# A change to a kernel

A Trainium2 kernel in raw Bass. Each change is traced through the code before it is run; then its result is given, and at the end why.

## The inputs

From the reference program:

~~~python
kernel_name = 'mk_prb_d1_jaxref_r4_b4c94a'
~~~

The reference program's inputs, by name, type and shape:

~~~text
L0_attn_x: float32 [4, 2048, 256]
L0_attn_Wq: float32 [256, 256]
L0_attn_bq: float32 [256]
L0_attn_Wk: float32 [256, 256]
L0_attn_bk: float32 [256]
L0_attn_Wv: float32 [256, 256]
L0_attn_bv: float32 [256]
L0_attn_Wp: float32 [256, 256]
L0_attn_bp: float32 [256]
L0_attn_bias_table: float32 [499, 16]
L0_attn_temperature: float32 [1]
L0_ffn_w1: float32 [1024, 256]
L0_ffn_b1: float32 [1024]
L0_ffn_w2: float32 [256, 1024]
L0_ffn_b2: float32 [256]
~~~

## The kernel

This version passes the check below. Parts that the changes do not touch are left out, as marked.

~~~python
from contextlib import ExitStack
import concourse.bass as bass
from concourse import mybir
ALU = mybir.AluOpType
ACT = mybir.ActivationFunctionType
AX = mybir.AxisListType
F32 = mybir.dt.float32
BF16 = mybir.dt.bfloat16
F16 = mybir.dt.float16
P = 128
BATCH, TOKENS, EMB = 4, 2048, 256
HEADS = 16
HDIM = EMB // HEADS
HIDDEN = 1024
TABLE = 499
EPS = 1e-5
KT = EMB // P
HT = HIDDEN // P
CHUNK = 512
TPC = CHUNK // P
CHUNKS = BATCH * TOKENS // CHUNK
CPB = TOKENS // CHUNK
NHEAD = BATCH * HEADS
QT = TOKENS // P
PARTS = 3
PAIRS = 6
SROWS = PAIRS * HDIM
MROWS = SROWS + PARTS
SLOTS = 3
VCOLS = 32
STEPS = QT
HALVES = 2
AHEAD = 4
FIRST_KEY = TOKENS - CHUNK
ORDER = "0m1m2v3"
WWIDE = CHUNK + 3 * P
REV = CHUNK + P - 2
DELTA = 1024
ITEMS = 2 * KT
LOW = 2.0 ** 11
X_SLOTS = 3
MADE = [("q", 0), ("q", 1), ("v", 0), ("v", 1), ("k", 0), ("k", 1)]
SPLIT = [i for i, (what, _) in enumerate(MADE) if what != "v"]
TURN_BANKS = (0, 1, 2)
ATT_BANK = 3
MAX_BANKS = (4, 6)
ALL_CHUNKS = QT * CPB
ALL_UNITS = QT * HALVES
ATT_STEP, PEAK_STEP = 3, STEPS - AHEAD + 2
ATT_AT, PEAK_AT = CPB * (ATT_STEP - 1), CPB * (PEAK_STEP - 1)
def place_of(chunk):
    return chunk + (chunk >= ATT_AT) + (chunk >= PEAK_AT)
ATT_PLACE, PEAK_PLACE, FIRST_PEAK_PLACE = ATT_AT, PEAK_AT + 1, -1 - CPB
CHUNK_AT = {place_of(c): c for c in range(-CPB, ALL_CHUNKS)}
def bank_at(place):
    return TURN_BANKS[place % 3]
def high_half(x):
    v = x.bitcast(BF16)
    return v[(slice(None),) * (len(v.shape) - 1) + (slice(1, None, 2),)]
def at_least(engine, sem, value):
    if isinstance(value, int) and value <= 0:
        return
    engine.wait_ge(sem, value)
def build(nc, x, wq, bq, wk, bk, wv, bv, wp, bp, table, temperature, w1, b1, w2, b2, out):
    with ExitStack() as ctx:
        def sb(name, shape, dt=F32):
            return ctx.enter_context(nc.sbuf_tensor(name, shape, dt))
        def sem(name):
            return ctx.enter_context(nc.semaphore(name))
        parts_dram = nc.dram_tensor("parts_dram", [2, PARTS, BATCH * EMB, TOKENS], BF16).ap()
        base_dram = nc.dram_tensor("base_dram", [BATCH * TOKENS, EMB], F32).ap()
        delta_dram = nc.dram_tensor("delta_dram", [2, HEADS, DELTA], F32).ap()
# ... lines 73 to 76 left out
        vo = sb("vo", [P, NHEAD, QT, HDIM])
# ... lines 78 to 85 left out
        alpha2_row = sb("alpha2_row", [P, EMB])
# ... lines 87 to 90 left out
        b2_row = sb("b2_row", [P, EMB])
# ... lines 92 to 103 left out
        hid = sb("hid", [P, HT, CHUNK])
        hid_low = sb("hid_low", [P, HT, CHUNK], BF16)
        qk_val = sb("qk_val", [P, 2, CHUNK])
        qk_rest = sb("qk_rest", [P, 2, CHUNK])
        qk_part = sb("qk_part", [P, 2, PARTS, CHUNK], BF16)
        base = sb("base", [P, TPC, EMB])
        stack_room = sb("stack_room", [P, 2, SLOTS, TOKENS], BF16)
        q_stack = stack_room[:, 0]
        k_stack = stack_room[:, 1]
        exps = sb("exps", [P, 2, TOKENS])
        v_ones = sb("v_ones", [P, QT, VCOLS])
        bias_max = xn[:].rearrange("p t c -> p (t c)")[:, 0:WWIDE]
        bias_exp = xt[:, 0]
        peaks = sb("peaks", [P, QT, CPB])
        peak = sb("peak", [P, QT])
        zeros = sb("zeros", [P, QT])
        neg_peak = sb("neg_peak", [P, 2, QT])
        peak_parts = sb("peak_parts", [P, P // QT, QT], BF16)
        peak_rows = sb("peak_rows", [PARTS * QT, P], BF16)
        att_t = xt_rest[:, 0]
        rden = sb("rden", [P, TPC, CPB])
        hid_rest = exps[:].rearrange("p a (b c) -> p (a b) c", c=CHUNK)
        w1_raw = exps[:, 0].rearrange("p (t c) -> p t c", t=HT)
        w2_raw = exps[:, 1].rearrange("p (t c) -> p t c", t=KT)
        signs = (k_stack[:, 0], k_stack[:, 1])
        negative = k_stack[:, 2]
        room = q_stack.rearrange("p s t -> p (s t)").bitcast(F32)
        table_in = room[:, 0:4 * HEADS].rearrange("p (t h) -> p t h", t=4)
        bp_row = room[:, EMB:2 * EMB]
        table_t = room[0:HEADS, 2 * EMB:2 * EMB + TABLE]
        delta = room[0:HEADS, DELTA:2 * DELTA]
        delta_rev = room[0:HEADS, 2 * DELTA:3 * DELTA]
        diag = base[:, 0:KT, 0:P]
        all_ones = base[:, KT, 0:P]
        o_in = (xn, base)
        o_t = (xt, xt_rest)
        base_in = x_in
        ps = ctx.enter_context(nc.psum_tensor("ps", [P, 8, CHUNK], F32))
        proj_loaded = sem("proj_loaded")
        w1_loaded = sem("w1_loaded")
        w_loaded = sem("w_loaded")
        consts = sem("consts")
        ident_ok = sem("ident_ok")
        setup_step = sem("setup_step")
        signs_ok = sem("signs_ok")
        alpha1_ok = sem("alpha1_ok")
        alpha2_turned = sem("alpha2_turned")
        sign_turned = sem("sign_turned")
        sign_copied = sem("sign_copied")
        table_turned = sem("table_turned")
        delta_ok = sem("delta_ok")
        delta_stored = sem("delta_stored")
        x_loaded = sem("x_loaded")
        ln_step = sem("ln_step")
        var_ok = sem("var_ok")
        std_ok = sem("std_ok")
        xn_ok = sem("xn_ok")
        xt_turned = sem("xt_turned")
        xt_ok = sem("xt_ok")
        xt_step = sem("xt_step")
# ... lines 164 to 170 left out
        y_ready = sem("y_ready")
        y_taken = [sem("y_taken0"), sem("y_taken1")]
        split_step = sem("split_step")
        part1_ok = sem("part1_ok")
# ... lines 175 to 204 left out
        o_turned = sem("o_turned")
        ot_ok = [sem("ot_ok0"), sem("ot_ok1")]
        proj_ready = sem("proj_ready")
        out_ok = sem("out_ok")
        out_stored = [sem("out_stored0"), sem("out_stored1")]
        x_rows = x.rearrange("b (g t p) c -> p (b g) t c", t=TPC, p=P)
        out_rows = out.rearrange("b (g t p) c -> p (b g) t c", t=TPC, p=P)
        base_rows = base_dram.rearrange("(g t p) c -> p g t c", t=TPC, p=P)
        PROJ_LOADS, LOADS = 7, 7
        SIGN_GROUPS = HT * KT // TPC
        block = ctx.enter_context(nc.Block())
        @block.sync
        def _(sp):
            def row(v):
                return bass.AP(tensor=v.tensor, offset=v.offset, ap=[[0, P], [1, v.shape[0]]])
            def weight(w):
                return w.rearrange("(t p) c -> p t c", p=P)
            sp.dma_start(x_in[:, 0], x_rows[:, 0]).then_inc(x_loaded, 16)
            sp.dma_start(wq_sb[:], weight(wq)).then_inc(proj_loaded, 16)
            sp.dma_start(scale[:, :], row(temperature)).then_inc(proj_loaded, 16)
            sp.dma_start(bq_col[:, :], bq.rearrange("(t p) -> p t", p=P),
                         allow_slow_non_contiguous=True).then_inc(proj_loaded, 16)
            sp.dma_start(bk_col[:, :], bk.rearrange("(t p) -> p t", p=P),
                         allow_slow_non_contiguous=True).then_inc(proj_loaded, 16)
            sp.dma_start(bv_row[:, :], row(bv)).then_inc(proj_loaded, 16)
            sp.dma_start(wv_sb[:], weight(wv)).then_inc(proj_loaded, 16)
            sp.dma_start(wk_sb[:], weight(wk)).then_inc(proj_loaded, 16)
            sp.dma_start(w1_raw, w1.rearrange("(t p) c -> p t c", p=P)).then_inc(w1_loaded, 16)
            sp.dma_start(table_in[:, 0:3], table[0:3 * P, :].rearrange("(t p) h -> p t h", p=P)).then_inc(w_loaded, 16)
            sp.dma_start(table_in[0:TABLE - 3 * P, 3], table[3 * P:TABLE, :]).then_inc(w_loaded, 16)
            sp.dma_start(b1_col[:, :], b1.rearrange("(t p) -> p t", p=P),
                         allow_slow_non_contiguous=True).then_inc(w_loaded, 16)
            sp.dma_start(b2_row[:, :], row(b2)).then_inc(w_loaded, 16)
            sp.dma_start(bp_row[:, :], row(bp)).then_inc(w_loaded, 16)
            sp.dma_start(w2_raw, w2.rearrange("(t p) c -> p t c", p=P)).then_inc(w_loaded, 16)
            sp.dma_start(wproj[:], weight(wp)).then_inc(w_loaded, 16)
            def load_x(c):
                sp.wait_ge(x_loaded, 16 * c)
                sp.dma_start(x_in[:, bass.ds(c % X_SLOTS, 1)], x_rows[:, bass.ds(c, 1)]).then_inc(x_loaded, 16)
            def store_parts(c):
                rows = (c // CPB) * EMB
                cols = (c % CPB) * CHUNK
                for i in range(ITEMS):
                    sp.wait_ge(split_ok, ITEMS * c + i + 1)
                    dst = parts_dram[i // KT, :, bass.ds(rows + (i % KT) * P, P), bass.ds(cols, CHUNK)]
                    sp.dma_start(dst.rearrange("a r c -> r a c"), qk_part[:, i % 2]).then_inc(part_stored[i % 2], 16)
            def store_base(c):
                sp.wait_ge(base_ok, c + 1)
                sp.dma_start(base_rows[:, bass.ds(c, 1)], base[:]).then_inc(base_stored, 16)
            load_x(1)
            load_x(2)
            store_parts(0)
            sp.wait_ge(delta_ok, 1)
            sp.dma_start(delta_dram[0], delta).then_inc(delta_stored, 16)
            sp.dma_start(delta_dram[1], delta_rev).then_inc(delta_stored, 16)
            with sp.Fori(1, CHUNKS - 2) as c:
                store_parts(c)
                store_base(c - 1)
                load_x(c + 2)
            for c in range(CHUNKS - 2, CHUNKS):
                store_parts(c)
                store_base(c - 1)
            store_base(CHUNKS - 1)
            for i in range(2):
                sp.wait_ge(part_stored[i], 16 * 2 * CHUNKS)
            sp.wait_ge(base_stored, 16 * CHUNKS)
            sp.wait_ge(delta_stored, 2 * 16)
            def load_stack(n):
                slot = n % SLOTS
                at_least(sp, stack_loaded, 16 * 12 * n)
                at = 0
                for a in range(PARTS):
# ... lines 277 to 283 left out
                    at += k * HDIM
            def toeplitz(which, n, width):
                r = delta_dram[which, bass.ds(n % HEADS, 1), 0:width]
                return bass.AP(tensor=r.tensor, offset=r.offset, ap=[[1, P], [1, width]])
            def load_bias_max(n):
                if not isinstance(n, int) or n > 0:
                    sp.wait_ge(unit_done, ALL_UNITS * (n - 1) + 4 * HALVES)
                sp.dma_start(bias_max[:, :], toeplitz(0, n, WWIDE)).then_inc(bias_max_loaded, 16)
            def load_bias_exp(n):
                at_least(sp, scores_biased, 4 * n)
                sp.dma_start(bias_exp[:, :], toeplitz(1, n, CHUNK)).then_inc(bias_exp_loaded, 16)
            def load_peak(n):
                sp.wait_ge(peak_copied, n + 1)
                dst = q_stack[SROWS:MROWS, bass.ds(n % SLOTS, 1), :].rearrange("a s (t p) -> a (s t) p", p=P)
                sp.dma_start(dst, peak_rows[:, :]).then_inc(peak_loaded, 16)
# ... lines 299 to 302 left out
            load_peak(0)
            def head_loads(n, stack=True, peaks_too=True):
                if stack:
                    at_least(sp, scores_ready, ALL_CHUNKS * n)
                    load_stack(n + 2)
                load_bias_exp(n)
                if stack:
                    load_bias_max(n + 2)
                if peaks_too:
                    load_peak(n + 1)
# ... lines 313 to 317 left out
            def load_base(g, j):
                sp.dma_start(base_in[:, j], base_rows[:, bass.ds(g, 1)]).then_inc(base_loaded[j], 16)
            def store_out(g, j):
                sp.wait_ge(out_ok, g + 1)
                sp.dma_start(out_rows[:, bass.ds(g, 1)], base_in[:, j]).then_inc(out_stored[j], 16)
# ... lines 323 to 334 left out
        def _(pe):
            def turn_x(c):
                pe.wait_ge(xn_ok, c + 1)
                for k in range(KT):
                    at_least(pe, xt_ok, KT * c - KT + k + 1)
                    for t in range(TPC):
                        last = pe.transpose(ps[:, k, t * P:(t + 1) * P], xn[:, t, k * P:(k + 1) * P], ident[:, :])
                    last.then_inc(xt_turned, 1)
            def qkv(c, items=range(len(MADE))):
                if items[0] == 0:
                    pe.wait_ge(xt_ok, KT * (c + 1))
                for i in items:
# ... lines 347 to 363 left out
                    last.then_inc(qkv_ready, 1)
            def hidden(c, tiles):
                if tiles[0] == 0:
                    pe.wait_ge(xt_parts_ok, KT * (c + 1))
                for m in tiles:
                    i = len(MADE) + m
                    if m < 4:
                        pe.wait_ge(qkv_taken, 6 * c + i - 3)
                    else:
                        pe.wait_ge(h_taken, HT * c + m - 3)
                    for k in range(KT):
                        cols = slice(m * P, (m + 1) * P)
                        pe.matmul(ps[:, 2 + i % 4, :], sign1[:, k, cols], xt_high[:, k, :],
                                  start=(k == 0), stop=False)
                        last = pe.matmul(ps[:, 2 + i % 4, :], sign1_low[:, k, cols], xt_low[:, k, :],
                                         start=False, stop=(k == KT - 1))
                    last.then_inc(h_ready, 1)
            def ffn_out(c):
                for j in range(2):
                    pe.wait_ge(y_taken[j], c + 1)
                    for t in range(2):
                        tile = 2 * j + t
                        cols = slice(tile * P, (tile + 1) * P)
                        for m in range(HT):
                            if tile == 0:
                                pe.wait_ge(hid_parts_ok, HT * c + m + 1)
                            parts = (high_half(hid[:, m, cols]), high_half(hid_rest[:, m, cols]), hid_low[:, m, cols])
                            for a, h in enumerate(parts):
                                last = pe.matmul(ps[:, 6 + j, t * EMB:(t + 1) * EMB], h, sign2[:, m, :],
                                                 start=(m == 0 and a == 0), stop=(m == HT - 1 and a == PARTS - 1))
                    last.then_inc(y_ready, 1)
            def turn_signs(which, groups):
                pe.wait_ge(signs_ok, which + 1)
                for g in groups:
                    if g >= 2:
                        pe.wait_ge(sign_copied, SIGN_GROUPS * which + g - 1)
                    for j in range(TPC):
                        if not which:
                            k, t = g % KT, (g // KT) * TPC + j
                            at = (t * KT + k) * P
# ... lines 404 to 408 left out
                    last.then_inc(sign_turned, 1)
            def with_signs(c, which):
                if c > 0:
                    pe.wait_ge(xt_ok, KT * (c + 1))
                    turn_signs(which, range(2))
                    qkv(c, range(2))
                else:
                    qkv(c, range(2))
                    turn_signs(which, range(2))
                    qkv(c, range(2, 4))
                turn_signs(which, range(2, SIGN_GROUPS))
                qkv(c, range(4 if c == 0 else 2, len(MADE)))
                pe.wait_ge(sign_copied, SIGN_GROUPS * (which + 1))
            first, second = range(HT // 2), range(HT // 2, HT)
            pe.wait_ge(ident_ok, 2)
            turn_x(0)
            pe.wait_ge(proj_loaded, 16 * PROJ_LOADS)
            with_signs(0, 0)
            pe.wait_ge(w_loaded, 16 * LOADS)
            for t in range(4):
                rows = P if t < 3 else TABLE - 3 * P
                last = pe.transpose(ps[0:HEADS, 7, t * P:t * P + rows], table_in[0:rows, t, :], ident[0:rows, 0:rows])
            last.then_inc(table_turned, 1)
            hidden(0, first)
            turn_x(1)
            hidden(0, second)
            with_signs(1, 1)
            pe.wait_ge(alpha2_turned, 1)
            for k in range(KT):
                last = pe.matmul(ps[:, 6, k * P:(k + 1) * P], all_ones, diag[:, k], start=True, stop=True)
            last.then_inc(alpha2_turned, 1)
            ffn_out(0)
            hidden(1, first)
            turn_x(2)
            hidden(1, second)
            def chunk(c):
                qkv(c)
                ffn_out(c - 1)
                hidden(c, first)
                turn_x(c + 1)
                hidden(c, second)
            with pe.Fori(2, CHUNKS - 1) as c:
                chunk(c)
            qkv(CHUNKS - 1)
            ffn_out(CHUNKS - 2)
            hidden(CHUNKS - 1, range(HT))
            ffn_out(CHUNKS - 1)
            for j in range(2):
                pe.wait_ge(y_taken[j], CHUNKS + 1)
            pe.wait_ge(ones_ok, 3)
            def bank_free(n, place):
                before = place - 3
                first, final = (isinstance(n, int) and n == k for k in (0, NHEAD - 1))
                if before == ATT_PLACE and not first:
                    pe.wait_ge(att_ok, n)
                elif before == PEAK_PLACE and not final:
                    pe.wait_ge(peak_copied, n + 2)
                elif before == FIRST_PEAK_PLACE and first:
                    pe.wait_ge(peak_copied, 1)
                else:
                    if before in (ATT_PLACE, PEAK_PLACE):
                        before -= 3
                    if before >= -CPB:
                        pe.wait_ge(exp_done, ALL_CHUNKS * n + CPB + CHUNK_AT[before] + 1)
            def unit(n, s, half):
                if s == 0 and half == 0:
                    pe.wait_ge(stack_loaded, 16 * 12 * (n + 1))
                at_least(pe, unit_done, ALL_UNITS * n + HALVES * s + half - 1)
                for j in range(2):
                    at = (2 * half + j) * CHUNK
                    last = pe.matmul(ps[:, MAX_BANKS[half] + j, :],
                                     q_stack[0:SROWS, bass.ds(n % SLOTS, 1), s * P:(s + 1) * P],
                                     k_stack[0:SROWS, bass.ds(n % SLOTS, 1), at:at + CHUNK], start=True, stop=True)
                last.then_inc(unit_ready, 1)
            def turn_peak(n, body, place):
                pe.wait_ge(peak_split, n + 1)
                bank_free(body, place)
                pe.transpose(ps[:, bank_at(place), :].bitcast(BF16)[:, 0:P],
                             peak_parts[:].rearrange("p a t -> p (a t)"), ident16[:, :]).then_inc(peak_turned, 1)
            def turn_att(n):
                pe.wait_ge(att_copied, n + 1)
                if isinstance(n, int) and n == NHEAD - 1:
                    pe.wait_ge(exp_done, ALL_CHUNKS * NHEAD)
                    pe.wait_ge(att_ok, n)
                else:
                    bank_free(n + 1, ATT_PLACE)
                for t in range(TPC):
                    last = pe.transpose(ps[:, bank_at(ATT_PLACE), t * P:(t + 1) * P], att_t[:, t * P:(t + 1) * P],
                                        ident[:, :])
                last.then_inc(att_turned, 1)
            def scores(n, kt, c, body, chunk):
                if kt == 0 and c == 0:
                    pe.wait_ge(peak_loaded, 16 * (n + 1))
                bank_free(body, place_of(chunk))
                pe.matmul(ps[:, bank_at(place_of(chunk)), :],
                          k_stack[0:MROWS, bass.ds(n % SLOTS, 1), kt * P:(kt + 1) * P],
                          q_stack[0:MROWS, bass.ds(n % SLOTS, 1), c * CHUNK:(c + 1) * CHUNK],
                          start=True, stop=True).then_inc(scores_ready, 1)
            def times_v(n, kt):
                pe.wait_ge(exp_done, ALL_CHUNKS * n + CPB * (kt + 1))
                if kt % 8 == 0:
                    pe.wait_ge(v_copied, 2 * n + kt // 8 + 1)
                if kt == 0:
                    at_least(pe, att_copied, n)
                for c in range(CPB):
                    last = pe.matmul(ps[c * VCOLS:(c + 1) * VCOLS, ATT_BANK, :], v_ones[:, kt, :],
                                     exps[:, kt % 2, c * CHUNK:(c + 1) * CHUNK], start=(kt == 0), stop=(kt == QT - 1))
                last.then_inc(pv_done, 1)
            def head(n, first=False, ahead2=True, ahead1=True, more=True):
                for kt in range(1, STEPS + 1):
                    if kt == ATT_STEP and not first:
# ... lines 520 to 552 left out
            turn_att(NHEAD - 1)
            pe.wait_ge(att_ok, NHEAD)
            def turn_o(g, i):
                pe.wait_ge(o_copied, g + 1)
                for k in range(KT):
                    at_least(pe, ot_ok[k], g - 1)
                    for t in range(TPC):
                        last = pe.transpose(ps[:, 2 * i + k, t * P:(t + 1) * P], o_in[i][:, t, k * P:(k + 1) * P],
                                            ident[:, :])
                    last.then_inc(o_turned, 1)
            def project(g, i):
                for k in range(KT):
                    pe.wait_ge(ot_ok[k], g + 1)
                at_least(pe, out_ok, g - 1)
                for j in range(2):
                    for t in range(2):
                        for k in range(KT):
                            tile = 2 * j + t
                            last = pe.matmul(ps[:, 4 + 2 * i + j, t * EMB:(t + 1) * EMB],
                                             o_t[i][:, k, tile * P:(tile + 1) * P],
                                             wproj[:, k, :], start=(k == 0), stop=(k == KT - 1))
                    last.then_inc(proj_ready, 1)
            def pair(r, more=True):
                turn_o(2 * r + 1, 1)
                project(2 * r, 0)
                if more:
                    turn_o(2 * r + 2, 0)
                project(2 * r + 1, 1)
# ... lines 581 to 586 left out
        def _(act):
            def turned_signs(which, groups=range(SIGN_GROUPS)):
                for g in groups:
                    act.wait_ge(sign_turned, SIGN_GROUPS * which + g + 1)
                    src = ps[:, g % 2, :].bitcast(BF16)[:, 0:CHUNK]
                    k, t = g % KT, (g // KT) * TPC
                    if not which:
                        cols = slice(t * P, (t + TPC) * P)
                        act.activation(sign1_low[:, k, cols], src, ACT.Copy, scale=1.0 / LOW)
                        dst = sign1[:, k, cols]
                    else:
                        dst = sign2[:, t:t + TPC, k * P:(k + 1) * P]
                        src = src.rearrange("p (t c) -> p t c", t=TPC)
                    act.activation(dst, src, ACT.Copy).then_inc(sign_copied, 1)
            def root(c):
                act.wait_ge(var_ok, c + 1)
                act.activation(std[:, :], moments[:, :, 1], ACT.Sqrt, bias=eps_col[:, 0:1]).then_inc(std_ok, 1)
            def take_xt(c):
                at_least(act, qkv_ready, 6 * c)
                at_least(act, xt_parts_ok, KT * c)
                for k in range(KT):
                    act.wait_ge(xt_turned, KT * c + k + 1)
                    act.activation(xt[:, k, :], ps[:, k, :], ACT.Copy).then_inc(xt_ok, 1)
            def gelus(c, tiles):
                if tiles[0] == 0:
                    at_least(act, y_ready, 2 * c)
                for m in tiles:
                    act.wait_ge(h_ready, HT * c + m + 1)
                    act.activation(hid[:, m, :], ps[:, 2 + (len(MADE) + m) % 4, :], ACT.Gelu,
                                   bias=b1_col[:, m:m + 1], scale=alpha1[:, m:m + 1]).then_inc(h_taken, 1)
            def parts_qk(c, items=range(ITEMS)):
                for i in items:
                    at, s = ITEMS * c + i, i % 2
                    act.wait_ge(qkv_taken, 6 * c + SPLIT[i] + 1)
                    at_least(act, part_stored[s], 16 * (2 * c + i // 2))
                    act.activation(qk_part[:, s, 0, :], qk_val[:, s, :], ACT.Copy).then_inc(part1_ok, 1)
                    act.wait_ge(rest_ok, at + 1)
                    act.activation(qk_part[:, s, 1, :], qk_rest[:, s, :], ACT.Copy).then_inc(part2_ok, 1)
            def hidden(c):
                root(c + 1)
                gelus(c, range(HT // 2))
                take_xt(c + 1)
                gelus(c, range(HT // 2, HT))
            def chunk(c):
                parts_qk(c)
                hidden(c)
            root(0)
            take_xt(0)
            turned_signs(0, range(2))
            parts_qk(0, range(1))
            turned_signs(0, range(2, SIGN_GROUPS))
            parts_qk(0, range(1, ITEMS))
            act.wait_ge(alpha1_ok, 1)
            act.wait_ge(w_loaded, 16 * LOADS)
            hidden(0)
            turned_signs(1)
            chunk(1)
            with act.Fori(2, CHUNKS - 1) as c:
                chunk(c)
            parts_qk(CHUNKS - 1)
            gelus(CHUNKS - 1, range(HT))
            def exp(n, kt):
                at_least(act, pv_done, QT * n + kt - 1)
                for c in range(CPB):
                    act.wait_ge(scores_ready, ALL_CHUNKS * n + CPB * kt + c + 1)
                    if c == 0 and kt >= QT - 4:
                        act.wait_ge(scores_biased, 4 * n + kt - (QT - 4) + 1)
                    place = place_of(CPB * (kt - 1) + c)
                    act.activation(exps[:, kt % 2, c * CHUNK:(c + 1) * CHUNK], ps[:, bank_at(place), :],
                                   ACT.Exp).then_inc(exp_done, 1)
            def take_att(n):
                act.wait_ge(pv_done, QT * (n + 1))
                act.activation(att_t[:, :], ps[:, ATT_BANK, :], ACT.Copy).then_inc(att_copied, 1)
            def take_peak(n):
                act.wait_ge(peak_turned, n + 1)
                at_least(act, peak_loaded, 16 * n)
                early = isinstance(n, int) and n == 0
                bank = bank_at(FIRST_PEAK_PLACE if early else PEAK_PLACE)
                act.activation(peak_rows[:, :], ps[:, bank, :].bitcast(BF16)[0:PARTS * QT, 0:P],
                               ACT.Copy).then_inc(peak_copied, 1)
            def head(n, first=False, ahead=True, more=True):
                for kt in range(1, STEPS + 1):
                    if kt == 1 and not first:
                        take_att(n - 1)
                    if kt == PEAK_STEP and ahead:
                        take_peak(n + 1)
                    if kt < STEPS:
                        exp(n, kt)
                    elif more:
                        exp(n + 1, 0)
# ... lines 677 to 682 left out
            take_att(NHEAD - 1)
            act.wait_ge(att_ok, NHEAD)
            def copy_o(g, i):
                at_least(act, o_turned, KT * (g - 1))
                for t in range(TPC):
                    last = act.activation(o_in[i][:, t, :].rearrange("p (h d) -> p h d", h=HEADS),
                                          vo[:, bass.ds((g // CPB) * HEADS, HEADS),
                                             bass.ds((g % CPB) * TPC + t, 1), :].rearrange("p h o d -> p h (o d)"),
                                          ACT.Copy)
                last.then_inc(o_copied, 1)
# ... lines 693 to 698 left out
        def _(dve):
            count = [0]
            def link(ins):
                count[0] += 1
                ins.then_inc(setup_step, 1)
                dve.wait_ge(setup_step, count[0])
            def layernorm(c, steps):
                dve.wait_ge(x_loaded, 16 * (c + 1))
                slot = bass.ds(c % X_SLOTS, 1)
                for t in range(TPC):
                    last = dve.bn_stats(stats[:, t, :], x_in[:, slot, t, :].rearrange("p a c -> p (a c)"))
                    last.then_inc(ln_step, 1)
                dve.wait_ge(ln_step, steps + TPC)
                dve.memset(wait_here[:, :], 0.0)
                for t in range(TPC):
                    last = dve.bn_aggr(moments[:, t, :], stats[:, t, :])
                last.then_inc(var_ok, 1)
                dve.wait_ge(std_ok, c + 1)
                dve.reciprocal(rstd[:, :], std[:, :]).then_inc(ln_step, 1)
                dve.wait_ge(ln_step, steps + TPC + 1)
                at_least(dve, xt_turned, KT * c)
                for t in range(TPC):
                    last = dve.tensor_scalar(xn[:, t, :], x_in[:, slot, t, :].rearrange("p a c -> p (a c)"),
                                             moments[:, t, 0:1], rstd[:, t:t + 1], ALU.subtract, ALU.mult)
                last.then_inc(xn_ok, 1)
            LN_STEPS = TPC + 1
            def split_xt(c):
                at_least(dve, h_ready, HT * c)
                for k in range(KT):
                    done = 2 * (KT * c + k)
                    dve.wait_ge(xt_ok, KT * c + k + 1)
                    dve.tensor_copy(xt_high[:, k, :], xt[:, k, :]).then_inc(xt_step, 1)
                    dve.wait_ge(xt_step, done + 1)
                    dve.tensor_tensor(xt_rest[:, k, :], xt[:, k, :], xt_high[:, k, :], ALU.subtract).then_inc(xt_step, 1)
                    dve.wait_ge(xt_step, done + 2)
                    dve.tensor_scalar(xt_low[:, k, :], xt_rest[:, k, :], LOW, None, ALU.mult).then_inc(xt_parts_ok, 1)
            def take_qkv(c, items):
                for i in items:
                    what, j = MADE[i]
                    dve.wait_ge(qkv_ready, 6 * c + i + 1)
                    src = ps[:, 2 + i % 4, :]
                    if what != "v":
                        at = SPLIT.index(i)
                        s = at % 2
                        at_least(dve, split_ok, ITEMS * c + at - 1)
                        b = (bq_col if what == "q" else bk_col)[:, j:j + 1]
                        if what == "q":
                            dve.tensor_scalar(qk_val[:, s, :], src, b, scale[:, 0:1], ALU.add,
                                              ALU.mult).then_inc(qkv_taken, 1)
                        else:
                            dve.tensor_scalar(qk_val[:, s, :], src, b, None, ALU.add).then_inc(qkv_taken, 1)
                    else:
                        for t in range(2):
                            kt = (c % CPB) * TPC + 2 * j + t
                            last = dve.tensor_tensor(
                                vo[:, bass.ds((c // CPB) * HEADS, HEADS), bass.ds(kt, 1), :].rearrange("p h o d -> p h (o d)"),
                                src[:, t * EMB:(t + 1) * EMB].rearrange("p (h d) -> p h d", h=HEADS),
                                bv_row[:, :].rearrange("p (h d) -> p h d", h=HEADS), ALU.add)
                        last.then_inc(qkv_taken, 1)
            def split_hid(c):
                for m in range(HT):
                    dve.wait_ge(h_taken, HT * c + m + 1)
                    dve.tensor_tensor(hid_rest[:, m, :], hid[:, m, :], high_half(hid[:, m, :]),
                                      ALU.subtract).then_inc(hid_step, 1)
                    if m % 2:
                        dve.wait_ge(hid_step, HT * c + m + 1)
                        for k in (m - 1, m):
                            dve.tensor_tensor(hid_low[:, k, :], hid_rest[:, k, :], high_half(hid_rest[:, k, :]),
                                              ALU.subtract).then_inc(hid_parts_ok, 1)
            def take_y(c):
                at_least(dve, base_stored, 16 * c)
                for j in range(2):
                    dve.wait_ge(y_ready, 2 * c + j + 1)
                    dve.tensor_tensor(base[:, 2 * j:2 * j + 2, :], ps[:, 6 + j, :].rearrange("p (t c) -> p t c", t=2),
                                      alpha2_row[:, None, :].to_broadcast([P, 2, EMB]), ALU.mult).then_inc(y_taken[j], 1)
            def sign(which):
                raw = exps[:, which]
                link(dve.tensor_scalar(negative, raw, 0.0, None, ALU.is_lt))
                dve.scalar_tensor_tensor(out=signs[which], in0=raw, scalar=0.0, in1=negative,
                                         op0=ALU.is_gt, op1=ALU.subtract).then_inc(signs_ok, 1)
            def mean(which, dst, tiles, length):
                raw = exps[:, which]
                dve.wait_ge(signs_ok, which + 1)
                link(dve.scalar_tensor_tensor(out=raw, in0=raw, scalar=-1.0, in1=raw, op0=ALU.mult, op1=ALU.max))
                link(dve.tensor_reduce(dst, raw.rearrange("p (t c) -> p t c", t=tiles), AX.X, ALU.add))
                return dve.tensor_scalar(dst, dst, 1.0 / length, None, ALU.mult)
            early, late = range(4), range(4, len(MADE))
            dve.memset(all_ones, 1.0)
            dve.memset(delta[:, :], 0.0)
            dve.memset(delta_rev[:, :], 0.0)
            link(dve.memset(eps_col[:, :], EPS))
            layernorm(0, 0)
            dve.wait_ge(proj_loaded, 16 * PROJ_LOADS)
            link(dve.tensor_scalar(scale[:, :], scale[:, :], 0.1, 10.0, ALU.max, ALU.min))
            link(dve.tensor_scalar(scale[:, :], scale[:, :], float(EMB) ** 0.5, None, ALU.mult))
            link(dve.reciprocal(scale[:, :], scale[:, :]))
            dve.wait_ge(w1_loaded, 16)
            sign(0)
            take_qkv(0, range(2))
            mean(0, alpha1[:, :], HT, EMB).then_inc(alpha1_ok, 1)
            take_qkv(0, range(2, 4))
            split_xt(0)
            take_qkv(0, late)
            layernorm(1, LN_STEPS)
            dve.wait_ge(w_loaded, 16 * LOADS)
            sign(1)
            take_qkv(1, range(2))
            link(mean(1, alpha2[:, :], KT, HIDDEN))
            dve.wait_ge(ident_ok, 2)
            for k in range(KT):
                last = dve.tensor_scalar(diag[:, k], ident[:, :], alpha2[:, k:k + 1], None, ALU.mult)
            last.then_inc(alpha2_turned, 1)
            dve.wait_ge(table_turned, 1)
            dve.tensor_copy(table_t[:, 0:TABLE], ps[0:HEADS, 7, 0:TABLE]).then_inc(y_taken[1], 1)
            dve.wait_ge(y_taken[1], 1)
            link(dve.tensor_scalar(delta[:, 0:TABLE], table_t[:, 0:TABLE], table_t[:, TABLE - 1:TABLE],
                                   scale[0:HEADS, 0:1], ALU.subtract, ALU.mult))
            dve.tensor_copy(delta_rev[:, 0:REV + 1], delta[:, REV::-1]).then_inc(delta_ok, 1)
            dve.tensor_tensor(b2_row[:, :], b2_row[:, :], bp_row[:, :], ALU.add).then_inc(consts, 1)
            take_qkv(1, range(2, 4))
            split_hid(0)
            take_qkv(1, late)
            dve.wait_ge(alpha2_turned, 2)
            dve.tensor_copy(alpha2_row[:, :], ps[:, 6, 0:EMB]).then_inc(y_taken[0], 1)
            split_xt(1)
            layernorm(2, 2 * LN_STEPS)
            take_y(0)
            split_hid(1)
            def chunk(c):
                take_qkv(c, early)
                split_xt(c)
                take_qkv(c, late)
                layernorm(c + 1, LN_STEPS * (c + 1))
                take_y(c - 1)
                split_hid(c)
            with dve.Fori(2, CHUNKS - 1) as c:
                chunk(c)
            take_qkv(CHUNKS - 1, early)
            split_xt(CHUNKS - 1)
            take_qkv(CHUNKS - 1, late)
            take_y(CHUNKS - 2)
            split_hid(CHUNKS - 1)
            take_y(CHUNKS - 1)
            dve.memset(v_ones[:, :, HDIM:VCOLS], 1.0).then_inc(ones_ok, 1)
# ... lines 843 to 864 left out
            def take_max(n):
                dve.wait_ge(unit_done, ALL_UNITS * (n + 1))
                at_least(dve, peak_split, n)
                dve.tensor_reduce(peak[:, :], peaks[:, :, :], AX.X, ALU.max).then_inc(peak_ok, 1)
            def bias_scores(n, kt):
                t = kt - (QT - 4)
                if t == 0:
                    dve.wait_ge(bias_exp_loaded, 16 * (n + 1))
                dve.wait_ge(scores_ready, ALL_CHUNKS * n + CPB * kt + 1)
                width = P * (t + 1)
                bank = bank_at(place_of(CPB * (kt - 1)))
                dve.tensor_tensor(ps[:, bank, 0:width], ps[:, bank, 0:width], bias_exp[:, width - 1::-1],
                                  ALU.add).then_inc(scores_biased, 1)
            def normalise(n):
                dve.wait_ge(att_turned, n + 1)
                att = ps[:, bank_at(ATT_PLACE), :].rearrange("p (t c d) -> p t c d", t=TPC, c=CPB)
                dve.reciprocal(rden[:, :, :], att[:, :, :, HDIM]).then_inc(rden_ok, 1)
                dve.wait_ge(rden_ok, n + 1)
                dst = vo[:, bass.ds(n, 1), :, :].rearrange("p n (c t) d -> p t (n c) d", t=TPC)
                for t in range(TPC):
                    last = dve.tensor_tensor(dst[:, t], att[:, t, :, 0:HDIM],
                                             rden[:, t, :, None].to_broadcast([P, CPB, HDIM]), ALU.mult)
                last.then_inc(att_ok, 1)
            def head(n, first=False, ahead2=True, ahead1=True):
                for kt in range(1, STEPS + 1):
                    if QT - 4 <= kt < STEPS:
# ... lines 891 to 911 left out
            def take_o(g, i):
                at_least(dve, proj_ready, 2 * (g - 1))
                for k in range(KT):
                    dve.wait_ge(o_turned, KT * g + k + 1)
                    dve.tensor_copy(o_t[i][:, k, :], ps[:, 2 * i + k, :]).then_inc(ot_ok[k], 1)
            def sum_out(g, r, i):
                dve.wait_ge(base_loaded[i], 16 * (r + 1))
                for j in range(2):
                    dve.wait_ge(proj_ready, 2 * g + j + 1)
                    dst = base_in[:, i, 2 * j:2 * j + 2, :].rearrange("p t c -> p (t c)")
                    last = dve.tensor_tensor(dst, ps[:, 4 + 2 * i + j, :], dst, ALU.add)
                last.then_inc(out_ok, 1)
            def pair(r, more=True):
                take_o(2 * r + 1, 1)
                sum_out(2 * r, r, 0)
                if more:
                    take_o(2 * r + 2, 0)
                sum_out(2 * r + 1, r, 1)
            take_o(0, 0)
            pair(0)
            with dve.Fori(1, CHUNKS // 2 - 1) as r:
                pair(r)
            pair(CHUNKS // 2 - 1, more=False)
        @block.gpsimd
        def _(pool):
            def convert(out, in_):
                shape = list(in_.shape)
                zero = zeros[:, 0:1] if len(shape) == 2 else zeros[:, None, 0:1]
                return pool.tensor_tensor(out, in_, zero.to_broadcast(shape), ALU.add)
            for m in (ident, ident16):
                pool.memset(m[:, :], 0.0).then_inc(split_step, 1)
            pool.memset(peak_parts[:], 0.0).then_inc(ones_ok, 1)
            pool.memset(zeros[:, :], 0.0).then_inc(split_step, 1)
            pool.wait_ge(split_step, 3)
            for m in (ident, ident16):
                pool.affine_select(out=m[:, :], in_=m[:, :], compare_op=ALU.not_equal, fill=1.0, base=0,
                                   pattern=[[-1, P]], channel_multiplier=1).then_inc(ident_ok, 1)
            def add_base(c):
                slot = bass.ds(c % X_SLOTS, 1)
                for j in range(2):
                    pool.wait_ge(y_taken[j], c + 2)
                pool.tensor_tensor(base[:], base[:], x_in[:, slot].rearrange("p a t c -> p (a t) c"),
                                   ALU.add).then_inc(base_step, 1)
                pool.wait_ge(base_step, c + 1)
                pool.tensor_tensor(base[:], base[:], b2_row[:, None, :].to_broadcast([P, TPC, EMB]),
                                   ALU.add).then_inc(base_ok, 1)
            def rests_qk(c):
                for i in range(ITEMS):
                    at, s = ITEMS * c + i, i % 2
                    pool.wait_ge(part1_ok, at + 1)
                    pool.tensor_tensor(qk_rest[:, s, :], qk_val[:, s, :], qk_part[:, s, 0, :],
                                       ALU.subtract).then_inc(rest_ok, 1)
                    pool.wait_ge(part2_ok, at + 1)
                    pool.tensor_tensor(qk_part[:, s, 2, :], qk_rest[:, s, :], qk_part[:, s, 1, :],
                                       ALU.subtract).then_inc(split_ok, 1)
            rests_qk(0)
            pool.wait_ge(consts, 1)
            with pool.Fori(1, CHUNKS) as c:
                rests_qk(c)
                add_base(c - 1)
            add_base(CHUNKS - 1)
            def copy_v(n, part):
                at_least(pool, pv_done, QT * n - (8 if part == 0 else 0))
                rows = slice(8 * part, 8 * part + 8)
                convert(v_ones[:, rows, 0:HDIM],
                                 vo[:, bass.ds(n, 1), rows, :].rearrange("p n t d -> p (n t) d")).then_inc(v_copied, 1)
            def split_peak(n):
                pool.wait_ge(peak_ok, n + 1)
                at_least(pool, peak_turned, n)
                steps = 4 * n
                pool.tensor_tensor(neg_peak[:, 0, :], zeros[:, :], peak[:, :], ALU.subtract).then_inc(peak_step, 1)
                pool.wait_ge(peak_step, steps + 1)
                convert(peak_parts[:, 0, :], neg_peak[:, 0, :]).then_inc(peak_step, 1)
                pool.wait_ge(peak_step, steps + 2)
                pool.tensor_tensor(neg_peak[:, 1, :], neg_peak[:, 0, :], peak_parts[:, 0, :],
                                   ALU.subtract).then_inc(peak_step, 1)
                pool.wait_ge(peak_step, steps + 3)
                convert(peak_parts[:, 1, :], neg_peak[:, 1, :]).then_inc(peak_step, 1)
                pool.wait_ge(peak_step, steps + 4)
                pool.tensor_tensor(peak_parts[:, 2, :], neg_peak[:, 1, :], peak_parts[:, 1, :],
                                   ALU.subtract).then_inc(peak_split, 1)
            pool.wait_ge(qkv_taken, 6 * CHUNKS)
            copy_v(0, 0)
            copy_v(0, 1)
# ... lines 996 to 1000 left out
_INS = ['L0_attn_x', 'L0_attn_Wq', 'L0_attn_bq', 'L0_attn_Wk', 'L0_attn_bk', 'L0_attn_Wv', 'L0_attn_bv', 'L0_attn_Wp',
        'L0_attn_bp', 'L0_attn_bias_table', 'L0_attn_temperature', 'L0_ffn_w1', 'L0_ffn_b1', 'L0_ffn_w2', 'L0_ffn_b2']
def kernel(**inputs):
# ... lines 1004 to 1009 left out
    for name in _INS:
        a = _np.ascontiguousarray(inputs[name])
        arrays[f"in_{name}_dram"] = a
        args.append(nc.dram_tensor(f"in_{name}_dram", a.shape, _mybir.dt.from_np(a.dtype), kind="ExternalInput").ap())
    args.append(nc.dram_tensor("out_0_dram", (BATCH, TOKENS, EMB), F32, kind="ExternalOutput").ap())
# ... lines 1015 to 1018 left out
~~~

## The check

Each version is built for the chip and then run in the instruction-level simulator with its race detector on. The run must end, and the outputs must be finite and agree with the reference within bounds. A version can fail by a data race, a semaphore race, a deadlock, NaN or inf, wrong values, a read of memory that it has not written, or a refusal by the build. The simulator fills memory that was never written with NaN and refuses most reads of bytes that still belong to an earlier tile.

## Change 1, to the kernel above

~~~diff
--- before.py
+++ after.py
@@ -151,6 +151,8 @@
         sign_turned = sem("sign_turned")
         sign_copied = sem("sign_copied")
         table_turned = sem("table_turned")
+        table_copied = sem("table_copied")
+        alpha2_copied = sem("alpha2_copied")
         delta_ok = sem("delta_ok")
         delta_stored = sem("delta_stored")
         x_loaded = sem("x_loaded")
@@ -211,6 +213,7 @@
         out_rows = out.rearrange("b (g t p) c -> p (b g) t c", t=TPC, p=P)
         base_rows = base_dram.rearrange("(g t p) c -> p g t c", t=TPC, p=P)
         PROJ_LOADS, LOADS = 7, 7
+        FIRST_HALF = 6
         SIGN_GROUPS = HT * KT // TPC
         block = ctx.enter_context(nc.Block())
         @block.sync
@@ -380,7 +383,7 @@
                     last.then_inc(h_ready, 1)
             def ffn_out(c):
                 for j in range(2):
-                    pe.wait_ge(y_taken[j], c + 1)
+                    at_least(pe, y_taken[j], c)
                     for t in range(2):
                         tile = 2 * j + t
                         cols = slice(tile * P, (tile + 1) * P)
@@ -429,16 +432,18 @@
                 rows = P if t < 3 else TABLE - 3 * P
                 last = pe.transpose(ps[0:HEADS, 7, t * P:t * P + rows], table_in[0:rows, t, :], ident[0:rows, 0:rows])
             last.then_inc(table_turned, 1)
-            hidden(0, first)
+            hidden(0, range(FIRST_HALF))
             turn_x(1)
-            hidden(0, second)
+            hidden(0, range(FIRST_HALF, HT))
             with_signs(1, 1)
+            pe.wait_ge(table_copied, 1)
+            ffn_out(0)
             pe.wait_ge(alpha2_turned, 1)
             for k in range(KT):
-                last = pe.matmul(ps[:, 6, k * P:(k + 1) * P], all_ones, diag[:, k], start=True, stop=True)
+                last = pe.matmul(ps[:, 0, k * P:(k + 1) * P], all_ones, diag[:, k], start=True, stop=True)
             last.then_inc(alpha2_turned, 1)
-            ffn_out(0)
             hidden(1, first)
+            pe.wait_ge(alpha2_copied, 1)
             turn_x(2)
             hidden(1, second)
             def chunk(c):
@@ -454,7 +459,7 @@
             hidden(CHUNKS - 1, range(HT))
             ffn_out(CHUNKS - 1)
             for j in range(2):
-                pe.wait_ge(y_taken[j], CHUNKS + 1)
+                pe.wait_ge(y_taken[j], CHUNKS)
             pe.wait_ge(ones_ok, 3)
             def bank_free(n, place):
                 before = place - 3
@@ -622,23 +627,25 @@
                     act.activation(qk_part[:, s, 0, :], qk_val[:, s, :], ACT.Copy).then_inc(part1_ok, 1)
                     act.wait_ge(rest_ok, at + 1)
                     act.activation(qk_part[:, s, 1, :], qk_rest[:, s, :], ACT.Copy).then_inc(part2_ok, 1)
-            def hidden(c):
-                root(c + 1)
-                gelus(c, range(HT // 2))
+            def hidden(c, first):
+                gelus(c, range(first))
                 take_xt(c + 1)
-                gelus(c, range(HT // 2, HT))
+                gelus(c, range(first, HT))
             def chunk(c):
                 parts_qk(c)
-                hidden(c)
+                root(c + 1)
+                hidden(c, HT // 2)
             root(0)
             take_xt(0)
             turned_signs(0, range(2))
             parts_qk(0, range(1))
             turned_signs(0, range(2, SIGN_GROUPS))
-            parts_qk(0, range(1, ITEMS))
+            parts_qk(0, range(1, ITEMS - 1))
+            root(1)
+            parts_qk(0, range(ITEMS - 1, ITEMS))
             act.wait_ge(alpha1_ok, 1)
             act.wait_ge(w_loaded, 16 * LOADS)
-            hidden(0)
+            hidden(0, FIRST_HALF)
             turned_signs(1)
             chunk(1)
             with act.Fori(2, CHUNKS - 1) as c:
@@ -755,8 +762,8 @@
                                 src[:, t * EMB:(t + 1) * EMB].rearrange("p (h d) -> p h d", h=HEADS),
                                 bv_row[:, :].rearrange("p (h d) -> p h d", h=HEADS), ALU.add)
                         last.then_inc(qkv_taken, 1)
-            def split_hid(c):
-                for m in range(HT):
+            def split_hid(c, tiles=range(HT)):
+                for m in tiles:
                     dve.wait_ge(h_taken, HT * c + m + 1)
                     dve.tensor_tensor(hid_rest[:, m, :], hid[:, m, :], high_half(hid[:, m, :]),
                                       ALU.subtract).then_inc(hid_step, 1)
@@ -803,25 +810,27 @@
             dve.wait_ge(w_loaded, 16 * LOADS)
             sign(1)
             take_qkv(1, range(2))
+            dve.wait_ge(table_turned, 1)
+            dve.tensor_copy(table_t[:, 0:TABLE], ps[0:HEADS, 7, 0:TABLE]).then_inc(table_copied, 1)
+            dve.tensor_tensor(b2_row[:, :], b2_row[:, :], bp_row[:, :], ALU.add).then_inc(consts, 1)
+            split_hid(0, range(HT // 2))
+            take_qkv(1, range(2, 4))
+            split_hid(0, range(HT // 2, HT))
+            take_qkv(1, late)
+            split_xt(1)
             link(mean(1, alpha2[:, :], KT, HIDDEN))
             dve.wait_ge(ident_ok, 2)
             for k in range(KT):
                 last = dve.tensor_scalar(diag[:, k], ident[:, :], alpha2[:, k:k + 1], None, ALU.mult)
             last.then_inc(alpha2_turned, 1)
-            dve.wait_ge(table_turned, 1)
-            dve.tensor_copy(table_t[:, 0:TABLE], ps[0:HEADS, 7, 0:TABLE]).then_inc(y_taken[1], 1)
-            dve.wait_ge(y_taken[1], 1)
+            layernorm(2, 2 * LN_STEPS)
+            dve.wait_ge(table_copied, 1)
             link(dve.tensor_scalar(delta[:, 0:TABLE], table_t[:, 0:TABLE], table_t[:, TABLE - 1:TABLE],
                                    scale[0:HEADS, 0:1], ALU.subtract, ALU.mult))
             dve.tensor_copy(delta_rev[:, 0:REV + 1], delta[:, REV::-1]).then_inc(delta_ok, 1)
-            dve.tensor_tensor(b2_row[:, :], b2_row[:, :], bp_row[:, :], ALU.add).then_inc(consts, 1)
-            take_qkv(1, range(2, 4))
-            split_hid(0)
-            take_qkv(1, late)
             dve.wait_ge(alpha2_turned, 2)
-            dve.tensor_copy(alpha2_row[:, :], ps[:, 6, 0:EMB]).then_inc(y_taken[0], 1)
-            split_xt(1)
-            layernorm(2, 2 * LN_STEPS)
+            dve.tensor_copy(alpha2_row[:, :], ps[:, 0, 0:EMB]).then_inc(alpha2_copied, 1)
+            dve.wait_ge(alpha2_copied, 1)
             take_y(0)
             split_hid(1)
             def chunk(c):
@@ -949,7 +958,7 @@
             def add_base(c):
                 slot = bass.ds(c % X_SLOTS, 1)
                 for j in range(2):
-                    pool.wait_ge(y_taken[j], c + 2)
+                    pool.wait_ge(y_taken[j], c + 1)
                 pool.tensor_tensor(base[:], base[:], x_in[:, slot].rearrange("p a t c -> p (a t) c"),
                                    ALU.add).then_inc(base_step, 1)
                 pool.wait_ge(base_step, c + 1)
~~~

### Trace

1. The hunks, in order.
 - Semaphores `table_copied` and `alpha2_copied` are added, with constant `FIRST_HALF = 6`.
 - PE `ffn_out` waits for `y_taken[j]` at `c`, not `c + 1`. The final PE wait drops to `CHUNKS`, and pool `add_base` to `c + 1`.
 - PE prologue: `hidden(0)` splits 6/2. `ffn_out(0)` moves ahead of the alpha2 broadcast, behind `table_copied`. The broadcast moves from bank 6 to bank 0, and `alpha2_copied` guards `turn_x(2)`.
 - ACT: `root` leaves `hidden`, and `root(1)` comes before the last item of `parts_qk(0)`.
 - DVE: `split_hid` takes tiles. In the prologue the table copy, `consts`, `split_hid(0)` and `split_xt(1)` come before `mean(1, ...)`. `layernorm(2)` then comes before the delta computation, and the alpha2 copy last.

2. `y_taken` counts. Formerly each semaphore got one extra increment, from the table copy or the alpha2 copy. Both now go elsewhere, so `y_taken[j]` reaches c+1 after `take_y(c)`. `ffn_out(0)` needs 0, `ffn_out(1)` needs 1 and `ffn_out(15)` needs 15. The final wait is 16 and `add_base(c)` needs c+1. All are consistent.

3. Banks 6 and 7 for `ffn_out(0)`. Bank 7 held the table transposes; `pe.wait_ge(table_copied, 1)` follows the DVE read. Bank 6 no longer carries the broadcast. Closed.

4. Does bank 0 clash? Its earlier users are `turn_x(0)`, `turn_x(1)` and sign groups with even g. `with_signs(1, 1)` starts with `pe.wait_ge(xt_ok, KT * (c + 1))`, value 4, and ends waiting on every `sign_copied`. Both ACT readers are finished before the broadcast. `turn_x(2)` waits for `alpha2_copied`, which follows the DVE read. Bank 0 is safe.

5. `hidden(0, range(6))` against ACT. Tile m=5 needs `h_taken` 2, which `gelus(0, range(6))` supplies. `turn_x(1)` then needs `xn_ok` 2, hence `std_ok` 2, hence `root(1)`. ACT reaches `root(1)` after items 0, 1 and 2. DVE reaches `layernorm(1)` after items 4 and 5 of `take_qkv(0, ...)`, whose `split_ok` needs are 1 and 2. Item 2 needs `part_stored[0]` 16, from SP's first store. This chain moves. `qkv`, its waits included, and `turn_signs` are partly left out.

6. Is w2 still intact when `mean(1, ...)` reads it? `w2_raw = exps[:, 1]...`, and `mean` takes `raw = exps[:, which]`, so it reads `exps[:, 1]`. But `hid_rest = exps[:].rearrange("p a (b c) -> p (a b) c", c=CHUNK)`: tiles 0-3 lie in `exps[:, 0]` and tiles 4-7 in `exps[:, 1]`, as 4 x 512 = 2048 floats. The old order ran `mean(1)` before `split_hid(0)`. Now `split_hid(0, range(HT // 2, HT))` writes tiles 4-7 first. `sign(1)` ran earlier, so sign2 is sound, but alpha2 becomes a mean of absolute residues of hid. That value is wrong on every schedule.

7. The same bytes, seen from PE. `mean` first issues `scalar_tensor_tensor(out=raw, in0=raw, ...)`, which overwrites `exps[:, 1]` with absolute values. PE's `ffn_out(0)` reads `high_half(hid_rest[:, m, cols])` for m=4..7 in each of four tiles. Does anything hold the write until those reads end?
 - PE enters `ffn_out(0)` after `with_signs(1, 1)` and waits only for `table_copied`, `hid_parts_ok` up to 8 and nonpositive `y_taken`.
 - DVE between `split_hid(0)` and `mean(1)` waits for `qkv_ready` up to 12, `split_ok` up to 6, `h_ready` 8, `xt_ok` 4, its own `xt_step`, then `signs_ok` 2.
 - `qkv_ready` 12 comes from PE before `ffn_out(0)`. `h_ready` 8 comes from `hidden(0)`, earlier still. `split_ok` 6 passes through ACT `parts_qk(1)` items 0 and 1, which precede any ACT wait on `y_ready`.
 - The first signal after the reads is `y_ready`. DVE waits for it only in `take_y(0)`, far later.
 So a PE read and a DVE write of the same SBUF bytes are unordered. The Trainium skill's architecture page says the engines run in parallel and synchronise only through semaphores, and that unsynced concurrent access is a hazard. This is a data race.

8. Are both sides actually reached? DVE needs ACT to pass `turned_signs(1)` and items 0 and 1 of `parts_qk(1)`; those need `part_stored` 32 on each semaphore, supplied by `store_parts(0)`. Pool's `rests_qk(1)` needs `consts` 1, which now comes before `split_hid(0)`. PE needs `hid_parts_ok` 8, given before `mean`. Both sides run.

9. Moving delta behind `layernorm(2)`. SP after `store_parts(0)` does `sp.wait_ge(delta_ok, 1)`; only then does the Fori run `store_parts(1)`. ACT's `parts_qk(1)` item i=2 waits for `part_stored[0]` at 16 * (2 + 1) = 48. Chunk 0 supplies items 0 and 2, which is 32, so 48 needs chunk 1's first store. `root(2)` comes after `parts_qk(1)`, and DVE's `layernorm(2)` waits for `std_ok` 3 from `root(2)` before it can reach the op that signals `delta_ok`. The cycle is SP on DVE, DVE on ACT, ACT on SP. A hang also follows, on every schedule.

10. Remaining places. `alpha2_turned` still goes 1 from DVE, then 2 from PE. `diag` and `all_ones` live in `base`, which `take_y(0)` writes only after the `alpha2_turned` 2 wait, so that holds. `table_t` is read for delta behind `table_copied`. `b2_row` is written after `w_loaded` and read by pool behind `consts`.

11. Ranking. Three faults stand: the unordered overwrite of `hid_rest`, wrong alpha2 and the SP/DVE/ACT cycle. `mean(1)` and `ffn_out(0)` both run before DVE sticks in `layernorm(2)`, and outputs are never reached. With the race detector on, the expected first report is the race on `exps[:, 1]`, with the hang as the runner-up.

Verdict before the run: it fails with a data race (chance of passing: 2 in 100).

### Result

The version failed with a data race.

~~~text
RaceCondition: Single-core race (core 0)
WRITE(exps) without proper synchronization with prior op READ(exps) which is PE instruction #130, but this WRITE is only synchronized with PE instructions through #116.
Prior Instruction I-634 :  PE Matmult out=[dt.float32@ps_set+3072:[[4096, 128], [1, 256]]] in=[dt.bfloat16@sign2_set+1024:[[2048, 128], [1, 256]], dt.bfloat16@exps_set+4097:[[8192, 128], [2, 128]]] start_tensor_calc=False stop_tensor_calc=False tile_size=(128, 128) tile_position=(0, 0) 
Current Instruction I-4404 : DVE TensorScalarPtr wait:S[signs_ok]>=2 out=[dt.float32@exps_set+2048:[[4096, 128], [1, 2048]]] in=[dt.float32@exps_set+2048:[[4096, 128], [1, 2048]], -1, dt.float32@exps_set+2048:[[4096, 128], [1, 2048]]] op0=AluOpType.mult reverse0=False op1=AluOpType.max reverse1=False apply_transpose=False is_tensor_scalar_addr=False is_scalar_tensor_tensor=True is_tensor_tensor_scan=False negate_second_output=False  update:S[setup_step]++1
~~~

## Trying a fix

Steps 6 and 7: DVE I-4404, the first op of `mean(1, ...)`, rewrites `exps[:, 1]` while PE matmul I-634 (#130) reads `hid_rest` there; DVE knows PE only through #116. `mean` must precede the tiles 4-7 split. Step 9's cycle also needs `delta_ok` ahead of `layernorm(2)`.

~~~diff
--- before.py
+++ after.py
@@ -816,17 +816,17 @@
             split_hid(0, range(HT // 2))
             take_qkv(1, range(2, 4))
+            link(mean(1, alpha2[:, :], KT, HIDDEN))
             split_hid(0, range(HT // 2, HT))
             take_qkv(1, late)
             split_xt(1)
-            link(mean(1, alpha2[:, :], KT, HIDDEN))
             dve.wait_ge(ident_ok, 2)
             for k in range(KT):
                 last = dve.tensor_scalar(diag[:, k], ident[:, :], alpha2[:, k:k + 1], None, ALU.mult)
             last.then_inc(alpha2_turned, 1)
-            layernorm(2, 2 * LN_STEPS)
             dve.wait_ge(table_copied, 1)
             link(dve.tensor_scalar(delta[:, 0:TABLE], table_t[:, 0:TABLE], table_t[:, TABLE - 1:TABLE],
                                    scale[0:HEADS, 0:1], ALU.subtract, ALU.mult))
             dve.tensor_copy(delta_rev[:, 0:REV + 1], delta[:, REV::-1]).then_inc(delta_ok, 1)
+            layernorm(2, 2 * LN_STEPS)
             dve.wait_ge(alpha2_turned, 2)
             dve.tensor_copy(alpha2_row[:, :], ps[:, 0, 0:EMB]).then_inc(alpha2_copied, 1)
~~~

`mean(1, ...)` now reads w2 before tiles 4-7 replace it, and PE reads those tiles only behind later `hid_parts_ok` increments. The links keep `setup_step` in program order. `delta_ok` no longer needs `std_ok` 3, so SP can reach `store_parts(1)`, which ACT needs before `root(2)`. The alpha2 copy still follows `layernorm(2)`, and nothing that it awaits needs `alpha2_copied`. The main remaining risk is a bank or semaphore wait in a left-out line. Chance of passing: 87 in 100.

The patched version passed the check.

The pass confirms the two moves together; the patched version was not run on a chip. They cure the overwrite and the wrong alpha2: `mean(1, ...)` takes w2 before tiles 4-7 replace it. No run tested the `layernorm(2)` move alone, and step 9's hang never showed. Given up is part of the new DVE order: the split of tiles 4-7 again follows `mean(1, ...)`, and `layernorm(2)` follows the delta work.

## Why change 1 failed

The message shows the missing order, and the rule is that of the architecture page of the Trainium skill: engines synchronise only through semaphores.

Before the change, DVE issued `mean(1, ...)` ahead of `split_hid(0)`, and PE reads tiles 4-7 only behind `hid_parts_ok`, so that wait ordered PE's reads after `mean`.

A chip would be harmed (not run): PE could read overwritten residues, and by code order `mean` reads residues instead of w2.

The trace in hindsight. The forecast of a data race was right. Step 7 decided it, by listing DVE's waits before `mean(1, ...)` and finding none on a signal that PE gives after its reads.

Step 5 leans in part on the left-out `qkv` and `turn_signs`, as it says. The failing run stopped at the race, so it shows neither step 6's wrong alpha2 nor step 9's cycle, but the code supports both. The patched version has neither: w2 is averaged before the residues of tiles 4-7 are written, and `delta_ok` is given before DVE waits for `std_ok` 3.

To carry over. When an in-place operation moves later on its queue, list every view of its buffer that is written or read in between, and check that its input is still intact and that waits, direct or through other engines, order it after another engine's accesses to the bytes that it writes.
